# A change to a kernel

A Trainium2 kernel in raw Bass. Each change is traced through the code before it is run; then its result is given, and at the end why.

## The inputs

From the reference program:

~~~python
kernel_name = 'mk_gnn_preln_d1_gnn_r8_1869bc'
_drawn_inputs = setup_inputs
def setup_inputs(seed: int=0):
    np.random.seed(seed)
    _w = jnp.asarray
    def _rec_inputs():
        import jax
        import jax.numpy as jnp
        _gk = jax.random.key(seed)
        x = -0.0001006 + 1 * jax.random.normal(jax.random.fold_in(_gk, 1), (6250, 96), jnp.float32)
        src = jax.random.randint(jax.random.fold_in(_gk, 2), (200000,), 0, 6250, jnp.int32)
        dst = jnp.minimum((6250 * jax.random.uniform(jax.random.fold_in(_gk, 3), (200000,)) ** 2.0).astype(jnp.int32), 49999)
        _o = jnp.argsort(dst, stable=True)
        src = src[_o]
        dst = dst[_o]
        edge_attr_32 = 0.000196303 + 1.00016 * jax.random.normal(jax.random.fold_in(_gk, 11), (200000, 32), jnp.float32)
        return (x, src, dst, edge_attr_32)
    x, src, dst, edge_attr_32 = _rec_inputs()
    def _L0_gnn_setup():
        import jax, jax.numpy as jnp
        import numpy as np
        N, E = (6250, 100000)
        DIN = DOUT = 96
        DE = 32
        def _egnn_conv(x, src, dst, edge_attr, W_msg, W_edge, W_root, b):
            msg = x[src] @ W_msg + edge_attr @ W_edge
            agg = jax.ops.segment_max(msg, dst, num_segments=x.shape[0])
            agg = jnp.where(jnp.isneginf(agg), 0.0, agg)
            return agg + x @ W_root + b
        key = jax.random.key(seed)
        ks = jax.random.split(key, 10)
        rn = lambda k, sh, sc: jax.random.normal(k, sh, jnp.float32) * sc
        return {'X': rn(ks[0], (N, DIN), 1.0), 'edge_index': jax.random.randint(ks[1], (2, E), 0, N, jnp.int32), 'edge_attr': rn(ks[2], (E, DE), 1.0), 'W1_msg': rn(ks[3], (DIN, DOUT), DIN ** (-0.5)), 'W1_edge': rn(ks[4], (DE, DOUT), DE ** (-0.5)), 'W1_root': rn(ks[5], (DIN, DOUT), DIN ** (-0.5)), 'b1': jnp.zeros((DOUT,), jnp.float32), 'W2_msg': rn(ks[6], (DOUT, DOUT), DOUT ** (-0.5)), 'W2_edge': rn(ks[7], (DE, DOUT), DE ** (-0.5)), 'W2_root': rn(ks[8], (DOUT, DOUT), DOUT ** (-0.5)), 'b2': jnp.zeros((DOUT,), jnp.float32)}
    _L0_gnn_all = _L0_gnn_setup()
    _L0_gnn_in = {k: v for k, v in _L0_gnn_all.items() if k in ('W1_msg', 'W1_edge', 'W1_root', 'b1', 'W2_msg', 'W2_edge', 'W2_root', 'b2')}
    del _L0_gnn_all
    return {'x': x, 'src': src, 'dst': dst, 'edge_attr_32': edge_attr_32, 'L0_gnn_W1_msg': _L0_gnn_in['W1_msg'], 'L0_gnn_W1_edge': _L0_gnn_in['W1_edge'], 'L0_gnn_W1_root': _L0_gnn_in['W1_root'], 'L0_gnn_b1': _L0_gnn_in['b1'], 'L0_gnn_W2_msg': _L0_gnn_in['W2_msg'], 'L0_gnn_W2_edge': _L0_gnn_in['W2_edge'], 'L0_gnn_W2_root': _L0_gnn_in['W2_root'], 'L0_gnn_b2': _L0_gnn_in['b2']}
def setup_inputs(seed=0):
    import zlib
    import numpy as np
    out = dict(_drawn_inputs(seed))
    spreads = {'L0_gnn_b1': (0.0, 0.295), 'L0_gnn_b2': (0.0, 0.429)}
    factors = {}
    for name, (base, spread) in spreads.items():
        noise = np.random.default_rng([zlib.crc32(name.encode()), seed]).standard_normal(out[name].shape)
        drawn = base * np.exp(spread * noise) if base else spread * noise
        out[name] = jnp.asarray(drawn.astype(out[name].dtype))
    for name, factor in factors.items():
        out[name] = (out[name] * factor).astype(out[name].dtype)
    return out
~~~

## The kernel

This version passes the check below. Parts that the changes do not touch are left out, as marked.

~~~python
import concourse.bass as bass
from concourse import mybir
from contextlib import ExitStack
P = 128
N_NODES, N_EDGES, D, DE = 6250, 200000, 96, 32
NODE_CHUNK = 5
NODE_CHUNKS = 10
NODE_TILES = NODE_CHUNK * NODE_CHUNKS
NODE_ROWS = P * NODE_TILES
GROUP = 4
CHUNK_GROUPS = 7
CHUNK = GROUP * CHUNK_GROUPS
CHUNKS = 56
STEPS = CHUNK * CHUNKS
EDGE_ROWS = P * STEPS
ROUNDS = CHUNKS // 2
GROUPS = STEPS // GROUP
# ... lines 18 to 30 stand in the diff
    maxima_runs = maxima[0:EDGE_ROWS, :].rearrange("(p t) d -> p (t d)", p=P)
    y_runs = y_table.rearrange("(p k) d -> p (k d)", p=P)
    with ExitStack() as ctx:
        def sb(name, shape, dt=fp32):
# ... lines 35 to 54 stand in the diff
        signs = sb("signs", [P, SEARCH_COLS])
        row_f = sb("row_f", [P, SEARCH_COLS])
        row_i = sb("row_i", [P, SEARCH_COLS], i32)
        in_row = sb("in_row", [P, SEARCH_COLS])
        ends = sb("ends", [P, SEARCH_COLS])
        has_edges = sb("has_edges", [P, NODE_TILES])
        agg_row_f = sb("agg_row_f", [P, NODE_TILES])
        agg_row = sb("agg_row", [P, NODE_TILES], i32)
        agg_idx = sb("agg_idx", [P, 2, NODE_CHUNK], i32)
        agg = sb("agg", [P, 2, NODE_CHUNK * D])
# ... lines 65 to 72 stand in the diff
        w_edge_sb = sb("w_edge_sb", [P, 2, GROUP * D])
        bias_sb = sb("bias_sb", [P, 2, D])
        zero_row = sb("zero_row", [1, D])
        zero_state = sb("zero_state", [P, D])
        run_base_i = sb("run_base_i", [P, 1], i32)
        run_base = sb("run_base", [P, 1])
        dst_first = sb("dst_first", [P, 1])
        first_len = sb("first_len", [P, 1])
        goes_on = sb("goes_on", [P, 1])
        carry_cut = sb("carry_cut", [P, 1])
        one_segment = sb("one_segment", [P, 1])
        through = sb("through", [P, 1])
        through_cut = sb("through_cut", [P, D])
        through_cutT = sb("through_cutT", [D, P])
        patch_row_f = sb("patch_row_f", [P, 1])
        patch_row = sb("patch_row", [P, 1], i32)
        carryT = sb("carryT", [D, P + 1])
        patch_in = sb("patch_in", [P, D])
        patched = sb("patched", [P, D])
# ... lines 92 to 98 stand in the diff
        lastT_ps = psum[0:D, 3584:3584 + P]
        carry_ps = psum[:, 3584 + P:3584 + P + D]
        x_in = sem("x_in")
        ident_zeroed = sem("ident_zeroed")
        ident_ready = sem("ident_ready")
        blocks_zeroed = sem("blocks_zeroed")
        w_in = sem("w_in")
        zero_ready = sem("zero_ready")
        zero_stored = sem("zero_stored")
        search_in = sem("search_in")
        dst_in = sem("dst_in")
        pool_chain = sem("pool_chain")
        mids_ready = sem("mids_ready")
        signs_ready = sem("signs_ready")
        rows_found = sem("rows_found")
        rows_in = [sem(f"rows_in{b}") for b in range(SEARCH_COLS // SEARCH_BATCH)]
# ... lines 115 to 122 left out
        throughT_copied = sem("throughT_copied")
        patch_row_ready = sem("patch_row_ready")
        h_ready = sem("h_ready")
        hT_ready = sem("hT_ready")
        hT_copied = sem("hT_copied")
        node_ready = sem("node_ready")
        y_copied = sem("y_copied")
        y_stored = [sem("y_stored0"), sem("y_stored1")]
# ... lines 131 to 133 left out
        gathered = [sem(f"gathered{s}") for s in range(2 * CHUNK_GROUPS)]
        edge_ready = sem("edge_ready")
        same_ready = sem("same_ready")
        cut_ready = sem("cut_ready")
        msg_ready = sem("msg_ready")
        steps_done = sem("steps_done")
        maxima_stored = [sem("maxima_stored0"), sem("maxima_stored1")]
        lastT_ready = sem("lastT_ready")
        carryT_ready = sem("carryT_ready")
        carry_ready = sem("carry_ready")
        patch_in_ready = sem("patch_in_ready")
        patched_ready = sem("patched_ready")
# ... lines 146 to 153 stand in the diff
        def rounds(eng, layer, body):
            if layer == 0:
                body(0, 0)
                with eng.Fori(1, ROUNDS) as i:
                    body(i, i)
            else:
                with eng.Fori(0, ROUNDS) as i:
                    body(i, i + ROUNDS)
        def node_rounds(eng, stage, body):
            n = NODE_CHUNKS // 2
            if stage == 0:
                body(0, 0)
                with eng.Fori(1, n) as i:
                    body(i, i)
            else:
                with eng.Fori(0, n) as i:
                    body(i, i + n * stage)
        def past(n):
            return not (isinstance(n, int) and n < 1)
        def ring_chunk(half):
            return ring[:, half * CHUNK * D:(half + 1) * CHUNK * D]
        def ring_group(slot):
            return ring[:, slot * GROUP * D:(slot + 1) * GROUP * D]
        def ring_step(slot, j):
            at = (slot * GROUP + j) * D
            return ring[:, at:at + D]
# ... lines 180 to 186 stand in the diff
            sp.wait_ge(blocks_zeroed, 1)
            for layer in range(2):
# ... lines 189 to 200 stand in the diff
                                 .rearrange("a p c -> (a p) c")).then_inc(meta_in[half], 16)
                    if past(m):
                        sp.wait_ge(edge_ready, CHUNK_GROUPS * (2 * m + half - 1))
                    sp.dma_start(ea[:, half, :], ea_t[bass.ds(2 * i + half, 1), :, :]
# ... lines 205 to 217 stand in the diff
        def _(pool):
            links = [0]
            def link(ins):
                links[0] += 1
                ins.then_inc(pool_chain, 1)
                pool.wait_ge(pool_chain, links[0])
            link(pool.iota(node_id_i[:, :], pattern=[[1, SEARCH_COLS]], base=-1, channel_multiplier=NODE_TILES))
            link(pool.tensor_copy(node_id[:, :], node_id_i[:, :]))
# ... lines 226 to 231 stand in the diff
            pool.wait_ge(ident_zeroed, 1)
            pool.affine_select(out=ident[:, :], in_=ident[:, :], compare_op=ALU.not_equal, fill=1.0,
                               base=0, pattern=[[-1, P]], channel_multiplier=1).then_inc(ident_ready, 1)
            for b in range(SEARCH_COLS // SEARCH_BATCH):
                cols = slice(b * SEARCH_BATCH, (b + 1) * SEARCH_BATCH)
                pool.wait_ge(signs_ready, (b + 1) * SEARCH_BATCH)
                pool.tensor_scalar(row_f[:, cols], signs[:, cols], 0.5, SEARCH / 2,
                                   ALU.mult, ALU.add).then_inc(rows_found, 1)
                pool.wait_ge(rows_found, 2 * b + 1)
                pool.tensor_copy(row_i[:, cols], row_f[:, cols]).then_inc(rows_found, 1)
                pool.wait_ge(rows_found, 2 * b + 2)
                for k in range(b * SEARCH_BATCH, (b + 1) * SEARCH_BATCH):
                    pool.indirect_dma_start(
                        out=rows_sb[:, k, :], out_offset=None, in_=dst_rows[:, :],
                        in_offset=bass.IndirectOffsetOnAxis(ap=row_i[:, k:k + 1], axis=0),
                    ).then_inc(rows_in[b], 16)
            def gather_edges(layer):
                for half in range(2):
                    pool.wait_ge(y_stored[half], 16 * (NODE_CHUNKS // 2) * (layer + 1))
                def gather_round(i, m):
                    for half in range(2):
                        pool.wait_ge(meta_in[half], 16 * (m + 1))
                        if past(m):
                            pool.wait_ge(maxima_stored[half], 16 * m)
                            pool.wait_ge(steps_done, GROUP * (CHUNK_GROUPS * (2 * m + half - 1) + 1))
                        pool.nop(nofuse=True)
# ... lines 258 to 263 stand in the diff
                                    in_offset=bass.IndirectOffsetOnAxis(ap=meta_sb[:, half, t:t + 1], axis=0),
                                ).then_inc(gathered[slot], 16)
                rounds(pool, layer, gather_round)
            def patch_runs(layer):
                for half in range(2):
                    pool.wait_ge(maxima_stored[half], 16 * ROUNDS * (layer + 1))
                pool.wait_ge(patch_row_ready, 1)
                if layer:
                    pool.wait_ge(patch_stored, 16 * layer)
                pool.indirect_dma_start(
                    out=patch_in[:, :], out_offset=None, in_=maxima[:, :],
                    in_offset=bass.IndirectOffsetOnAxis(ap=patch_row[:, 0:1], axis=0),
                ).then_inc(patch_in_ready, 16)
                pool.wait_ge(patched_ready, layer + 1)
                pool.indirect_dma_start(
                    out=maxima[:, :], out_offset=bass.IndirectOffsetOnAxis(ap=patch_row[:, 0:1], axis=0),
# ... lines 280 to 282 left out
            def gather_aggregates(layer):
                pool.wait_ge(agg_rows_ready, 1)
                pool.wait_ge(zero_stored, 16)
                def agg_round(i, m):
                    n = m - NODE_CHUNKS // 2
                    for half in range(2):
                        wait_free(n, half)
                        pool.tensor_copy(agg_idx[:, half, :],
                                         agg_row[:, bass.ds((2 * i + half) * NODE_CHUNK, NODE_CHUNK)]
                                         ).then_inc(idx_ready, 1)
                        pool.wait_ge(idx_ready, 2 * n + half + 1)
                        pool.nop(nofuse=True)
                        for k in range(NODE_CHUNK):
                            pool.indirect_dma_start(
                                out=agg[:, half, k * D:(k + 1) * D], out_offset=None, in_=maxima[:, :],
                                in_offset=bass.IndirectOffsetOnAxis(ap=agg_idx[:, half, k:k + 1], axis=0),
# ... lines 299 to 305 stand in the diff
                    with pool.Fori(1, r) as i:
                        agg_round(i, i + r)
                else:
                    with pool.Fori(0, r) as i:
                        agg_round(i, i + 2 * r)
            for layer in range(2):
                gather_edges(layer)
                patch_runs(layer)
                gather_aggregates(layer)
        @block.scalar
        def _(act):
            act.wait_ge(search_in, 16)
            act.wait_ge(mids_ready, 1)
            for k in range(SEARCH_COLS):
                if k >= 2:
                    act.wait_ge(signs_ready, k - 1)
                nc.scalar.activation(junk_act[:, k % 2, :], row_last_sb[:, :], ACT.Sign, scale=-1.0,
                                     bias=node_mid[:, k:k + 1], accum_out=signs[:, k:k + 1]).then_inc(signs_ready, 1)
                if k == SEARCH_BATCH:
                    act.wait_ge(centred, 1)
                    nc.scalar.activation(squares, root_sb[:, :], ACT.Square).then_inc(squared, 1)
            act.wait_ge(var_ready, 1)
# ... lines 328 to 333 stand in the diff
                        n = 2 * m + half
# ... lines 335 to 352 stand in the diff
                rounds(act, layer, store_round)
            for layer in range(2):
                node_copies(layer)
                store_maxima(layer)
            for half in range(2):
                act.wait_ge(maxima_stored[half], 16 * ROUNDS * 2)
        @block.vector
        def _(dve):
            links = [0]
            def link(ins):
                links[0] += 1
                ins.then_inc(dve_chain, 1)
                dve.wait_ge(dve_chain, links[0])
            def tiles(ap):
                return ap.rearrange("p (k c) -> p k c", c=D)
            def per_tile(ap, n=NODE_TILES):
# ... lines 369 to 377 stand in the diff
            nc.vector.tensor_scalar(var, var, 1.0 / D, EPS, ALU.mult, ALU.add).then_inc(var_ready, 1)
# ... lines 379 to 387 stand in the diff
            link(nc.vector.tensor_scalar(one_segment[:, :], first_len[:, :], float(STEPS), None, ALU.is_equal))
            link(nc.vector.tensor_tensor(through[:, :], goes_on[:, :], one_segment[:, :], ALU.mult))
            link(nc.vector.tensor_scalar(through[:, :], through[:, :], -1.0, BIG, ALU.add, ALU.mult))
            nc.vector.tensor_copy(through_cut[:, :], through[:, 0:1].to_broadcast((P, D))).then_inc(through_ready, 1)
            link(nc.vector.scalar_tensor_tensor(patch_row_f[:, :], first_len[:, :], -1.0, run_base[:, :],
                                                ALU.add, ALU.add))
            nc.vector.tensor_copy(patch_row[:, :], patch_row_f[:, :]).then_inc(patch_row_ready, 1)
            link(nc.vector.memset(carryT[:, 0:1], 0.0))
            link(nc.vector.memset(zero_state[:, :], 0.0))
            def root_terms(stage, i, m):
                for half in range(2):
                    dve.wait_ge(node_ready, 2 * m + half + 1)
                    nc.vector.tensor_tensor(
                        tiles(root_sb[:, bass.ds((2 * i + half) * (NODE_CHUNK * D), NODE_CHUNK * D)]),
# ... lines 402 to 407 stand in the diff
                        dve.wait_ge(hT_ready, 2 * m + half - 1)
                    nc.vector.scalar_tensor_tensor(
                        tiles(h[:, half, :]),
                        tiles(root_sb[:, bass.ds((2 * i + half) * (NODE_CHUNK * D), NODE_CHUNK * D)]), 0.0,
# ... lines 412 to 417 stand in the diff
                        dve.wait_ge(rows_in[k // SEARCH_BATCH], 16 * SEARCH_BATCH)
                    ins = nc.vector.tensor_scalar(junk_dve[:, 0:SEARCH], rows_sb[:, k, :], node_id[:, k:k + 1],
                                                  0.0, ALU.is_le, ALU.add, accum_out=in_row[:, k:k + 1])
                    link(ins)
                link(nc.vector.scalar_tensor_tensor(ends[:, :], row_f[:, :], float(SEARCH), in_row[:, :],
                                                    ALU.mult, ALU.add))
                link(nc.vector.tensor_tensor(has_edges[:, :], ends[:, 1:], ends[:, 0:NODE_TILES], ALU.is_gt))
                link(nc.vector.scalar_tensor_tensor(agg_row_f[:, :], ends[:, 1:], -1.0 - EDGE_ROWS,
                                                    has_edges[:, :], ALU.add, ALU.mult))
                link(nc.vector.tensor_scalar(agg_row_f[:, :], agg_row_f[:, :], float(EDGE_ROWS), None, ALU.add))
                nc.vector.tensor_copy(agg_row[:, :], agg_row_f[:, :]).then_inc(agg_rows_ready, 1)
            def reduce_edges(layer):
                def edge_round(i, m):
                    for half in range(2):
                        dve.wait_ge(meta_in[half], 16 * (m + 1))
                        nc.vector.tensor_tensor(same[:, half, :], meta_sb[:, half, CHUNK:2 * CHUNK],
                                                meta_sb[:, half, CHUNK + 1:META], ALU.is_equal).then_inc(same_ready, 1)
                        dve.wait_ge(same_ready, 2 * m + half + 1)
                        nc.vector.tensor_scalar(cut[:, half, :], same[:, half, :], -1.0, BIG,
                                                ALU.add, ALU.mult).then_inc(cut_ready, 1)
                        dve.wait_ge(cut_ready, 2 * m + half + 1)
# ... lines 439 to 448 stand in the diff
                                prev = ring_step(0, before % (2 * CHUNK))
                                if past(GROUP * n + j):
                                    dve.wait_ge(steps_done, GROUP * n + j)
                                else:
# ... lines 453 to 459 stand in the diff
                dve.wait_ge(throughT_copied, 1)
                nc.vector.tensor_tensor_scan(carryT[:, 1:P + 1], through_cutT[:, :], lastT_ps, 0.0,
                                             ALU.add, ALU.max).then_inc(carryT_ready, 1)
                dve.wait_ge(carry_ready, layer + 1)
                dve.wait_ge(patch_in_ready, 16 * (layer + 1))
                nc.vector.scalar_tensor_tensor(patched[:, :], carry_ps, carry_cut[:, 0:1], patch_in[:, :],
                                               ALU.add, ALU.max).then_inc(patched_ready, 1)
            def update(stage):
                def update_round(i, m):
                    n = m - NODE_CHUNKS // 2
                    for half in range(2):
# ... lines 471 to 494 stand in the diff
                    with dve.Fori(1, r) as i:
                        update_round(i, i + 2 * r)
                else:
# ... lines 498 to 503 stand in the diff
            reduce_edges(1)
            carry_runs(1)
            update(2)
        @block.tensor
        def _(pe):
            pe.wait_ge(ident_ready, 1)
# ... lines 510 to 526 stand in the diff
                            pe.wait_ge(root_stored, n - 1)
                        for k in range(NODE_CHUNK):
                            for term in range(2):
                                last = nc.tensor.matmul(
                                    node_ps(half, term)[:, k * D:(k + 1) * D], hT[:, half, k * P:(k + 1) * P],
                                    w_node_sb[:, stage, term * D:(term + 1) * D], start=True, stop=True)
                        last.then_inc(node_ready, 1)
                node_rounds(pe, stage, product_round)
            def edge_products(layer):
# ... lines 536 to 550 stand in the diff
                if layer:
                    pe.wait_ge(patched_ready, layer)
                nc.tensor.transpose(lastT_ps, ring_step(2 * CHUNK_GROUPS - 1, GROUP - 1),
                                    ident[:, :]).then_inc(lastT_ready, 1)
                pe.wait_ge(carryT_ready, layer + 1)
                nc.tensor.transpose(carry_ps, carryT[:, 0:P], ident[0:D, 0:D]).then_inc(carry_ready, 1)
                pe.wait_ge(patched_ready, layer + 1)
            for layer in range(2):
                node_products(layer)
                edge_products(layer)
                carry_transposes(layer)
def kernel(**inputs):
    import numpy as np
    import concourse.bacc as bacc
    from concourse.bass_utils import run_bass_kernel_spmd
    def get(name):
        return np.asarray(inputs[name])
    x = np.zeros((NODE_ROWS, D), np.float32)
    x[:N_NODES] = get("x")
    src = np.zeros(EDGE_ROWS, np.int32)
    src[:N_EDGES] = get("src")
    dst = np.full(EDGE_ROWS, NODE_ROWS, np.int32)
    dst[:N_EDGES] = get("dst")
    ea = np.zeros((EDGE_ROWS, DE), np.float32)
    ea[:N_EDGES] = get("edge_attr_32")
    before = np.full(EDGE_ROWS, -1, np.int32)
    before.reshape(P, STEPS)[:, 1:] = dst.reshape(P, STEPS)[:, :-1]
    prev_last = np.full((P, 1), -1, np.int32)
    prev_last[1:, 0] = dst.reshape(P, STEPS)[:-1, -1]
    by_chunk = lambda a: a.reshape(P, CHUNKS, CHUNK).transpose(1, 0, 2)
# ... lines 581 to 589 stand in the diff
        "dst_rows": dst_rows,
        "row_last": dst_rows[:, -1].reshape(1, SEARCH),
        "w_node1": np.concatenate([get("L0_gnn_W1_msg"), get("L0_gnn_W1_root")], axis=1),
        "w_node2": np.concatenate([get("L0_gnn_W2_msg"), get("L0_gnn_W2_root")], axis=1),
        "w_edge1": get("L0_gnn_W1_edge"),
        "w_edge2": get("L0_gnn_W2_edge"),
        "bias1": get("L0_gnn_b1").reshape(1, D),
        "bias2": get("L0_gnn_b2").reshape(1, D),
    }
    arrays = {name: np.ascontiguousarray(a) for name, a in arrays.items()}
    nc = bacc.Bacc("TRN2", target_bir_lowering=False, num_devices=1)
# ... lines 601 to 607 stand in the diff
    return r.results[0]["out"][:N_NODES]
~~~

## The check

Each version is built for the chip and then run in the instruction-level simulator with its race detector on. The run must end, and the outputs must be finite and agree with the reference within bounds. A version can fail by a data race, a semaphore race, a deadlock, NaN or inf, wrong values, a read of memory that it has not written, or a refusal by the build. The simulator fills memory that was never written with NaN and refuses most reads of bytes that still belong to an earlier tile.

## Change 1, to the kernel above

~~~diff
--- before.py
+++ after.py
@@ -18,13 +18,15 @@
 SEARCH = 448
 SEARCH_COLS = NODE_TILES + 1
 SEARCH_BATCH = 17
+HOT = {1: 3, 3: 3, 5: 3}
+HOTS = len(HOT)
 META = 2 * CHUNK + 1
 assert SEARCH * SEARCH == EDGE_ROWS and SEARCH_COLS % SEARCH_BATCH == 0
 BIG = 3.4e38
 EPS = 1e-5
 SLOPE = 0.01
-def build(nc, x, meta, ea_t, dst_runs, prev_last, dst_rows, row_last, w_nodes, w_edges, biases, out):
-    fp32, i32 = mybir.dt.float32, mybir.dt.int32
+def build(nc, x, meta, hot_src, ea_t, dst_runs, prev_last, dst_rows, row_last, w_nodes, w_edges, biases, out):
+    fp32, bf16, i32 = mybir.dt.float32, mybir.dt.bfloat16, mybir.dt.int32
     ALU, ACT, AX = mybir.AluOpType, mybir.ActivationFunctionType, mybir.AxisListType
     y_table = nc.dram_tensor("y_table", (NODE_ROWS, D), fp32, kind="Internal").ap()
     maxima = nc.dram_tensor("maxima", (EDGE_ROWS + 1, D), fp32, kind="Internal").ap()
@@ -35,20 +37,32 @@
             return ctx.enter_context(nc.sbuf_tensor(name, shape, dt))
         def sem(name):
             return ctx.enter_context(nc.semaphore(name))
-        x_sb = sb("x_sb", [P, NODE_TILES * D])
         root_sb = sb("root_sb", [P, NODE_TILES * D])
         ring = sb("ring", [P, 2 * CHUNK * D])
-        squares = ring[:, 0:NODE_TILES * D]
+        x_sb = ring[:, 0:NODE_TILES * D]
+        squares = x_sb
         ea = sb("ea", [P, 2, CHUNK_GROUPS * P])
         meta_sb = sb("meta_sb", [P, 2, META], i32)
         same = sb("same", [P, 2, CHUNK])
         cut = sb("cut", [P, 2, CHUNK])
-        dst_sb = sb("dst_sb", [P, STEPS], i32)
+        y_parts = sb("y_parts", [P, 3, NODE_TILES * D], bf16)
+        dst_sb = y_parts[:, 0, 0:2 * STEPS].bitcast(i32)
+        dst_junk = y_parts[:, 1, 0:STEPS]
         prev_sb = sb("prev_sb", [P, 1], i32)
-        rows_sb = sb("rows_sb", [P, SEARCH_COLS, SEARCH], i32)
+        search_space = sb("search_space", [P, SEARCH_COLS * SEARCH], i32)
+        rows_sb = search_space[:, :].rearrange("p (k c) -> p k c", c=SEARCH)
+        wide = search_space[:, 0:(HOTS + 1) * NODE_TILES * P // 2].bitcast(bf16).rearrange(
+            "p (q k e) -> p q k e", k=NODE_TILES, e=P)
+        tile_no = wide[:, HOTS, :, :]
+        tile_row_i = sb("tile_row_i", [P, NODE_TILES], i32)
+        tile_row = sb("tile_row", [P, NODE_TILES], bf16)
+        hot_sb = sb("hot_sb", [P, 2, HOTS * P], i32)
+        hot_tile = sb("hot_tile", [P, 2, HOTS * P], bf16)
+        minus_base = sb("minus_base", [P, 1])
+        rest = sb("rest", [P, 2, NODE_CHUNK * D])
         row_last_sb = sb("row_last_sb", [P, SEARCH], i32)
         junk_act = sb("junk_act", [P, 2, SEARCH], mybir.dt.bfloat16)
-        junk_dve = sb("junk_dve", [P, STEPS], mybir.dt.bfloat16)
+        junk_dve = sb("junk_dve", [P, SEARCH], bf16)
         node_id_i = sb("node_id_i", [P, SEARCH_COLS], i32)
         node_id = sb("node_id", [P, SEARCH_COLS])
         node_mid = sb("node_mid", [P, SEARCH_COLS])
@@ -65,8 +79,8 @@
         h = sb("h", [P, 2, NODE_CHUNK * D])
         hT = sb("hT", [D, 2, NODE_CHUNK * P])
         y_sb = sb("y_sb", [P, 2, NODE_CHUNK * D])
-        pre = sb("pre", [P, 2, NODE_CHUNK * D])
-        res = sb("res", [P, 2, NODE_CHUNK * D])
+        x_again = rest
+        res = y_sb
         stats = sb("stats", [P, 4, NODE_TILES])
         ident = sb("ident", [P, P])
         w_node_sb = sb("w_node_sb", [D, 2, 2 * D])
@@ -92,7 +106,8 @@
         psum = ctx.enter_context(nc.psum_tensor("psum", [P, 8 * 512], fp32))
         def edge_bank(g):
             return psum[:, 512 * g:512 * g + GROUP * D]
-        hT_ps = psum[0:D, 0:NODE_CHUNK * P]
+        def hT_ps(half):
+            return psum[0:D, 3072 * half:3072 * half + NODE_CHUNK * P]
         def node_ps(half, term):
             bank = 2 + 2 * half + term
             return psum[:, 512 * bank:512 * bank + NODE_CHUNK * D]
@@ -146,8 +161,16 @@
         patch_stored = sem("patch_stored")
         idx_ready = sem("idx_ready")
         agg_in = [sem("agg_in0"), sem("agg_in1")]
-        pre_ready = sem("pre_ready")
-        act_ready = sem("act_ready")
+        updated = sem("updated")
+        x_again_in = [sem("x_again_in0"), sem("x_again_in1")]
+        hot_in = [sem("hot_in0"), sem("hot_in1")]
+        hot_tile_ready = sem("hot_tile_ready")
+        onehot_ready = sem("onehot_ready")
+        y_hi_ready = sem("y_hi_ready")
+        rest_ready = sem("rest_ready")
+        y_mid_ready = sem("y_mid_ready")
+        y_parts_ready = sem("y_parts_ready")
+        sum_ready = sem("sum_ready")
         res_ready = sem("res_ready")
         out_stored = [sem("out_stored0"), sem("out_stored1")]
         block = ctx.enter_context(nc.Block())
@@ -180,7 +203,7 @@
         @block.sync
         def _(sp):
             sp.dma_start(row_last_sb[:, :], row_last.to_broadcast((P, SEARCH))).then_inc(search_in, 16)
-            sp.dma_start(x_sb[:, :], x.rearrange("(p k) d -> p (k d)", p=P)).then_inc(x_in, 16)
+            sp.dma_start(x_sb, x.rearrange("(p k) d -> p (k d)", p=P)).then_inc(x_in, 16)
             for layer in range(2):
                 sp.dma_start(w_node_sb[:, layer, :], w_nodes[layer]).then_inc(w_in, 16)
                 sp.dma_start(bias_sb[:, layer, :], biases[layer].to_broadcast((P, D))).then_inc(w_in, 16)
@@ -189,12 +212,19 @@
                 for j in range(GROUP):
                     sp.dma_start(w_edge_sb[j * DE:(j + 1) * DE, layer, j * D:(j + 1) * D],
                                  w_edges[layer]).then_inc(w_in, 16)
-            sp.dma_start(dst_sb[:, :], dst_runs).then_inc(dst_in, 16)
+            sp.dma_start(dst_sb, dst_runs).then_inc(dst_in, 16)
             sp.dma_start(prev_sb[:, :], prev_last).then_inc(dst_in, 16)
             sp.wait_ge(zero_ready, 1)
             sp.dma_start(maxima[EDGE_ROWS:EDGE_ROWS + 1, :], zero_row[:, :]).then_inc(zero_stored, 16)
+            def load_hot(c, half):
+                sp.dma_start(hot_sb[:, half, :], hot_src[c, :, :].rearrange("a b c -> (a b) c")
+                             .to_broadcast((P, HOTS * P))).then_inc(hot_in[half], 16)
+            load_hot(slice(0, 1), 0)
             def load_round(i, m):
                 for half in range(2):
+                    if past(2 * m + half):
+                        sp.wait_ge(hot_tile_ready, 2 * m + half)
+                    load_hot(bass.ds(2 * i + half + 1, 1), 1 - half)
                     if past(m):
                         sp.wait_ge(steps_done, GROUP * CHUNK_GROUPS * (2 * m + half - 1))
                     sp.dma_start(meta_sb[:, half, :], meta[bass.ds(2 * i + half, 1), :, :]
@@ -205,13 +235,23 @@
                                  .rearrange("a p c -> (a p) c")).then_inc(ea_in[half], 16)
             rounds(sp, 0, load_round)
             rounds(sp, 1, load_round)
+            x_runs = x.rearrange("(p k) d -> p (k d)", p=P)
             out_runs = out.rearrange("(p k) d -> p (k d)", p=P)
+            sp.wait_ge(y_parts_ready, 2 * NODE_CHUNKS)
             def store_round(i, m):
+                for half in range(2):
+                    if past(i):
+                        sp.wait_ge(res_ready, 2 * i + half - 1)
+                    sp.dma_start(x_again[:, half, :],
+                                 x_runs[:, bass.ds((2 * i + half) * (NODE_CHUNK * D), NODE_CHUNK * D)]
+                                 ).then_inc(x_again_in[half], 16)
                 for half in range(2):
                     sp.wait_ge(res_ready, 2 * i + half + 1)
                     sp.dma_start(out_runs[:, bass.ds((2 * i + half) * (NODE_CHUNK * D), NODE_CHUNK * D)],
                                  res[:, half, :]).then_inc(out_stored[half], 16)
-            node_rounds(sp, 2, store_round)
+            store_round(0, 0)
+            with sp.Fori(1, NODE_CHUNKS // 2) as i:
+                store_round(i, i)
             for half in range(2):
                 sp.wait_ge(out_stored[half], 16 * (NODE_CHUNKS // 2))
         @block.gpsimd
@@ -226,6 +266,9 @@
             pool.tensor_scalar(node_mid[:, :], node_id[:, :], 0.5, None, ALU.add).then_inc(mids_ready, 1)
             link(pool.iota(run_base_i[:, :], pattern=[[0, 1]], base=0, channel_multiplier=STEPS))
             pool.tensor_copy(run_base[:, :], run_base_i[:, :]).then_inc(mids_ready, 1)
+            pool.tensor_scalar(minus_base[:, :], node_id[:, 0:1], 1.0, -1.0, ALU.add, ALU.mult).then_inc(mids_ready, 1)
+            link(pool.iota(tile_row_i[:, :], pattern=[[1, NODE_TILES]], base=0, channel_multiplier=0))
+            pool.tensor_copy(tile_row[:, :], tile_row_i[:, :]).then_inc(mids_ready, 1)
             pool.memset(w_edge_sb[:, :, :], 0.0).then_inc(blocks_zeroed, 1)
             pool.memset(zero_row[:, :], 0.0).then_inc(zero_ready, 1)
             pool.memset(ident[:, :], 0.0).then_inc(ident_zeroed, 1)
@@ -258,6 +301,8 @@
                         for g in range(CHUNK_GROUPS):
                             slot = half * CHUNK_GROUPS + g
                             for j in range(GROUP):
+                                if HOT.get(g) == j:
+                                    continue
                                 t = g * GROUP + j
                                 pool.indirect_dma_start(
                                     out=ring_step(slot, j), out_offset=None, in_=y_table[:, :],
@@ -299,7 +344,7 @@
                             ).then_inc(agg_in[half], 16)
                 def wait_free(n, half):
                     if past(n):
-                        pool.wait_ge(pre_ready, 2 * n + half - 1)
+                        pool.wait_ge(updated, 2 * n + half - 1)
                 r = NODE_CHUNKS // 2
                 if layer == 0:
                     agg_round(0, r)
@@ -328,6 +373,12 @@
             nc.scalar.activation(stats[:, 2, :], stats[:, 1, :], ACT.Sqrt).then_inc(std_ready, 1)
             act.wait_ge(throughT_ready, 1)
             nc.scalar.copy(through_cutT[:, :], lastT_ps).then_inc(throughT_copied, 1)
+            act.wait_ge(mids_ready, 3)
+            def place_hot(half):
+                nc.scalar.activation(hot_tile[:, half, :], hot_sb[:, half, :], ACT.Identity,
+                                     bias=minus_base[:, 0:1]).then_inc(hot_tile_ready, 1)
+            act.wait_ge(hot_in[0], 16)
+            place_hot(0)
             def node_copies(stage):
                 def copy_round(i, m):
                     for half in range(2):
@@ -335,18 +386,26 @@
                         act.wait_ge(hT_ready, n + 1)
                         if past(m):
                             act.wait_ge(node_ready, n - 1)
-                        nc.scalar.copy(hT[:, half, :], hT_ps).then_inc(hT_copied, 1)
+                        nc.scalar.copy(hT[:, half, :], hT_ps(half)).then_inc(hT_copied, 1)
+                    for half in range(2):
+                        n = 2 * m + half
+                        cols = bass.ds((2 * i + half) * (NODE_CHUNK * D), NODE_CHUNK * D)
                         act.wait_ge(node_ready, n + 1)
                         if past(m):
                             act.wait_ge(y_stored[half], 16 * m)
+                            act.wait_ge(rest_ready, n - 1)
                         nc.scalar.copy(y_sb[:, half, :], node_ps(half, 0)).then_inc(y_copied, 1)
                         act.wait_ge(y_copied, n + 1)
-                        act.dma_start(y_runs[:, bass.ds((2 * i + half) * (NODE_CHUNK * D), NODE_CHUNK * D)],
-                                      y_sb[:, half, :]).then_inc(y_stored[half], 16)
+                        act.dma_start(y_runs[:, cols], y_sb[:, half, :]).then_inc(y_stored[half], 16)
+                        nc.scalar.copy(y_parts[:, 0, cols], y_sb[:, half, :]).then_inc(y_hi_ready, 1)
                 node_rounds(act, stage, copy_round)
             def store_maxima(layer):
                 def store_round(i, m):
                     for half in range(2):
+                        act.wait_ge(hot_in[1 - half], 16 * (m + 1 + half))
+                        if past(2 * m + half):
+                            act.wait_ge(onehot_ready, HOTS * (2 * m + half))
+                        place_hot(1 - half)
                         act.wait_ge(steps_done, CHUNK * (2 * m + half + 1))
                         act.dma_start(maxima_runs[:, bass.ds((2 * i + half) * (CHUNK * D), CHUNK * D)],
                                       ring_chunk(half)).then_inc(maxima_stored[half], 16)
@@ -369,9 +428,9 @@
                 return ap.unsqueeze(2).to_broadcast((P, n, D))
             mean, var, std, rstd = (stats[:, s, :] for s in range(4))
             dve.wait_ge(x_in, 16)
-            link(nc.vector.tensor_reduce(mean, tiles(x_sb[:, :]), axis=AX.X, op=ALU.add))
+            link(nc.vector.tensor_reduce(mean, tiles(x_sb), axis=AX.X, op=ALU.add))
             link(nc.vector.tensor_scalar(mean, mean, 1.0 / D, None, ALU.mult))
-            nc.vector.tensor_tensor(tiles(root_sb[:, :]), tiles(x_sb[:, :]), per_tile(mean),
+            nc.vector.tensor_tensor(tiles(root_sb[:, :]), tiles(x_sb), per_tile(mean),
                                     ALU.subtract).then_inc(centred, 1)
             dve.wait_ge(squared, 1)
             link(nc.vector.tensor_reduce(var, tiles(squares), axis=AX.X, op=ALU.add))
@@ -379,9 +438,9 @@
             dve.wait_ge(std_ready, 1)
             link(nc.vector.reciprocal(rstd, std))
             dve.wait_ge(dst_in, 32)
-            dve.wait_ge(mids_ready, 2)
+            dve.wait_ge(mids_ready, 4)
             link(nc.vector.tensor_copy(dst_first[:, :], dst_sb[:, 0:1]))
-            link(nc.vector.tensor_scalar(junk_dve[:, :], dst_sb[:, :], dst_first[:, 0:1], 0.0, ALU.is_equal,
+            link(nc.vector.tensor_scalar(dst_junk, dst_sb, dst_first[:, 0:1], 0.0, ALU.is_equal,
                                          ALU.add, accum_out=first_len[:, :]))
             link(nc.vector.tensor_tensor(goes_on[:, :], prev_sb[:, :], dst_first[:, :], ALU.is_equal))
             link(nc.vector.tensor_scalar(carry_cut[:, :], goes_on[:, :], -1.0, BIG, ALU.add, ALU.mult))
@@ -402,6 +461,18 @@
                         tiles(node_ps(half, 1)),
                         bias_sb[:, stage, :].unsqueeze(1).to_broadcast((P, NODE_CHUNK, D)),
                         ALU.add).then_inc(root_stored, 1)
+            def split_y(i, m):
+                for half in range(2):
+                    n = 2 * m + half
+                    cols = bass.ds((2 * i + half) * (NODE_CHUNK * D), NODE_CHUNK * D)
+                    dve.wait_ge(y_hi_ready, n + 1)
+                    nc.vector.tensor_tensor(rest[:, half, :], y_sb[:, half, :], y_parts[:, 0, cols],
+                                            ALU.subtract).then_inc(rest_ready, 1)
+                    dve.wait_ge(rest_ready, n + 1)
+                    nc.vector.tensor_copy(y_parts[:, 1, cols], rest[:, half, :]).then_inc(y_mid_ready, 1)
+                    dve.wait_ge(y_mid_ready, n + 1)
+                    nc.vector.tensor_tensor(y_parts[:, 2, cols], rest[:, half, :], y_parts[:, 1, cols],
+                                            ALU.subtract).then_inc(y_parts_ready, 1)
             def norm_round(i, m):
                 for half in range(2):
                     if past(m):
@@ -412,6 +483,13 @@
                         per_tile(stats[:, 3, bass.ds((2 * i + half) * NODE_CHUNK, NODE_CHUNK)], NODE_CHUNK),
                         ALU.max, ALU.mult).then_inc(h_ready, 1)
                 root_terms(0, i, m)
+                split_y(i, m)
+            def build_onehot(q, half, built):
+                dve.wait_ge(hot_tile_ready, built)
+                nc.vector.tensor_tensor(
+                    wide[:, q, :, :],
+                    hot_tile[:, half, q * P:(q + 1) * P].unsqueeze(1).to_broadcast((P, NODE_TILES, P)),
+                    tile_no, ALU.is_equal).then_inc(onehot_ready, 1)
             def find_ends():
                 for k in range(SEARCH_COLS):
                     if k % SEARCH_BATCH == 0:
@@ -439,10 +517,11 @@
                         for g in range(CHUNK_GROUPS):
                             slot = half * CHUNK_GROUPS + g
                             n = CHUNK_GROUPS * (2 * m + half) + g
-                            dve.wait_ge(gathered[slot], 16 * GROUP * (m + 1))
+                            dve.wait_ge(gathered[slot], 16 * (GROUP - (g in HOT)) * (m + 1))
                             dve.wait_ge(edge_ready, n + 1)
-                            nc.vector.tensor_tensor(ring_group(slot), ring_group(slot), edge_bank(g),
-                                                    ALU.add).then_inc(msg_ready, 1)
+                            own = GROUP * D if g not in HOT else HOT[g] * D
+                            nc.vector.tensor_tensor(ring_group(slot)[:, 0:own], ring_group(slot)[:, 0:own],
+                                                    edge_bank(g)[:, 0:own], ALU.add).then_inc(msg_ready, 1)
                             dve.wait_ge(msg_ready, n + 1)
                             for j in range(GROUP):
                                 before = slot * GROUP + j - 1
@@ -453,7 +532,10 @@
                                     prev = zero_state[:, :]
                                 nc.vector.scalar_tensor_tensor(
                                     ring_step(slot, j), prev, cut[:, half, g * GROUP + j:g * GROUP + j + 1],
-                                    ring_step(slot, j), ALU.add, ALU.max).then_inc(steps_done, 1)
+                                    edge_bank(g)[:, j * D:(j + 1) * D] if HOT.get(g) == j else ring_step(slot, j),
+                                    ALU.add, ALU.max).then_inc(steps_done, 1)
+                            if g in HOT:
+                                build_onehot(list(HOT).index(g), 1 - half, 2 * m + half + 2)
                 rounds(dve, layer, edge_round)
             def carry_runs(layer):
                 dve.wait_ge(lastT_ready, layer + 1)
@@ -471,24 +553,24 @@
                         cols = bass.ds((2 * i + half) * (NODE_CHUNK * D), NODE_CHUNK * D)
                         c = 2 * n + half
                         dve.wait_ge(agg_in[half], 16 * NODE_CHUNK * (n + 1))
-                        nc.vector.tensor_tensor(pre[:, half, :], agg[:, half, :], root_sb[:, cols],
-                                                ALU.add).then_inc(pre_ready, 1)
-                        dve.wait_ge(pre_ready, c + 1)
+                        nc.vector.tensor_tensor(agg[:, half, :], agg[:, half, :], root_sb[:, cols],
+                                                ALU.add).then_inc(sum_ready, 1)
+                        dve.wait_ge(sum_ready, c + 1)
                         if stage == 1:
                             dve.wait_ge(hT_ready, 2 * m + half - 1)
                         nc.vector.scalar_tensor_tensor(
-                            h[:, half, :], pre[:, half, :], SLOPE, pre[:, half, :],
-                            ALU.mult, ALU.max).then_inc(h_ready if stage == 1 else act_ready, 1)
+                            h[:, half, :], agg[:, half, :], SLOPE, agg[:, half, :],
+                            ALU.mult, ALU.max).then_inc(updated, 1)
                         if stage == 2:
-                            dve.wait_ge(act_ready, 2 * i + half + 1)
-                            free_res(i, half)
-                            nc.vector.tensor_tensor(res[:, half, :], h[:, half, :], x_sb[:, cols],
+                            dve.wait_ge(updated, c + 1)
+                            dve.wait_ge(x_again_in[half], 16 * (i + 1))
+                            if past(i):
+                                dve.wait_ge(out_stored[half], 16 * i)
+                            nc.vector.tensor_tensor(res[:, half, :], h[:, half, :], x_again[:, half, :],
                                                     ALU.add).then_inc(res_ready, 1)
                     if stage == 1:
                         root_terms(1, i, m)
-                def free_res(i, half):
-                    if past(i):
-                        dve.wait_ge(out_stored[half], 16 * i)
+                        split_y(i, m)
                 r = NODE_CHUNKS // 2
                 if stage == 2:
                     update_round(0, 2 * r)
@@ -498,6 +580,9 @@
                     node_rounds(dve, stage, update_round)
             node_rounds(dve, 0, norm_round)
             find_ends()
+            link(nc.vector.tensor_copy(tile_no, tile_row[:, :].unsqueeze(2).to_broadcast((P, NODE_TILES, P))))
+            for q in range(HOTS):
+                build_onehot(q, 0, 1)
             reduce_edges(0)
             carry_runs(0)
             update(1)
@@ -510,17 +595,23 @@
             pe.wait_ge(w_in, 16 * (4 + 2 * GROUP))
             pe.wait_ge(through_ready, 1)
             nc.tensor.transpose(lastT_ps, through_cut[:, :], ident[:, :]).then_inc(throughT_ready, 1)
+            pe.wait_ge(throughT_copied, 1)
             def node_products(stage):
                 def product_round(i, m):
                     for half in range(2):
                         n = 2 * m + half
-                        pe.wait_ge(h_ready, n + 1)
-                        if past(n):
-                            pe.wait_ge(hT_copied, n)
+                        if stage == 0:
+                            pe.wait_ge(h_ready, n + 1)
+                        else:
+                            pe.wait_ge(updated, n - NODE_CHUNKS + 1)
+                        if past(m):
+                            pe.wait_ge(hT_copied, n - 1)
                         for k in range(NODE_CHUNK):
-                            last = nc.tensor.transpose(hT_ps[:, k * P:(k + 1) * P],
+                            last = nc.tensor.transpose(hT_ps(half)[:, k * P:(k + 1) * P],
                                                        h[:, half, k * D:(k + 1) * D], ident[:, :])
                         last.then_inc(hT_ready, 1)
+                    for half in range(2):
+                        n = 2 * m + half
                         pe.wait_ge(hT_copied, n + 1)
                         if past(m):
                             pe.wait_ge(y_copied, n - 1)
@@ -536,15 +627,26 @@
                 for_nodes = NODE_CHUNKS * (layer + 1)
                 pe.wait_ge(y_copied, for_nodes)
                 pe.wait_ge(root_stored, for_nodes)
+                pe.wait_ge(y_parts_ready, for_nodes)
                 def edge_round(i, m):
                     for half in range(2):
                         pe.wait_ge(ea_in[half], 16 * (m + 1))
                         for g in range(CHUNK_GROUPS):
                             n = CHUNK_GROUPS * (2 * m + half) + g
                             if past(n - CHUNK_GROUPS + 1):
-                                pe.wait_ge(msg_ready, n - CHUNK_GROUPS + 1)
-                            nc.tensor.matmul(edge_bank(g), ea[:, half, g * P:(g + 1) * P],
-                                             w_edge_sb[:, layer, :], start=True, stop=True).then_inc(edge_ready, 1)
+                                pe.wait_ge(steps_done, GROUP * (n - CHUNK_GROUPS + 1))
+                            last = nc.tensor.matmul(edge_bank(g), ea[:, half, g * P:(g + 1) * P],
+                                                    w_edge_sb[:, layer, :], start=True, stop=g not in HOT)
+                            if g in HOT:
+                                j, q = HOT[g], list(HOT).index(g)
+                                pe.wait_ge(onehot_ready, HOTS * (2 * m + half) + q + 1)
+                                for k in range(NODE_TILES):
+                                    for part in range(3):
+                                        last = nc.tensor.matmul(
+                                            edge_bank(g)[:, j * D:(j + 1) * D], wide[:, q, k, :],
+                                            y_parts[:, part, k * D:(k + 1) * D],
+                                            start=False, stop=(k, part) == (NODE_TILES - 1, 2))
+                            last.then_inc(edge_ready, 1)
                 rounds(pe, layer, edge_round)
             def carry_transposes(layer):
                 pe.wait_ge(steps_done, STEPS * (layer + 1))
@@ -581,9 +683,13 @@
     meta = np.concatenate([by_chunk(src), by_chunk(before)[:, :, :1], by_chunk(dst)], axis=2)
     ea_t = ea.reshape(P, CHUNKS, CHUNK_GROUPS, GROUP, DE).transpose(1, 3, 4, 2, 0)
     dst_rows = dst.reshape(SEARCH, SEARCH)
+    hot_steps = [GROUP * g + j for g, j in HOT.items()]
+    hot_src = src.reshape(P, CHUNKS, CHUNK)[:, :, hot_steps].transpose(1, 2, 0).reshape(CHUNKS, 1, HOTS * P)
+    hot_src = np.concatenate([hot_src, hot_src[:1]])
     arrays = {
         "x_rows": x,
         "meta": meta,
+        "hot_src": hot_src,
         "ea_t": ea_t.reshape(CHUNKS, GROUP * DE, CHUNK_GROUPS * P),
         "dst_runs": dst.reshape(P, STEPS),
         "prev_last": prev_last,
@@ -601,7 +707,7 @@
     ap = {name: nc.dram_tensor(name, a.shape, mybir.dt.from_np(a.dtype), kind="ExternalInput").ap()
           for name, a in arrays.items()}
     out = nc.dram_tensor("out", (NODE_ROWS, D), mybir.dt.float32, kind="ExternalOutput").ap()
-    build(nc, ap["x_rows"], ap["meta"], ap["ea_t"], ap["dst_runs"], ap["prev_last"], ap["dst_rows"],
+    build(nc, ap["x_rows"], ap["meta"], ap["hot_src"], ap["ea_t"], ap["dst_runs"], ap["prev_last"], ap["dst_rows"],
           ap["row_last"], [ap["w_node1"], ap["w_node2"]], [ap["w_edge1"], ap["w_edge2"]],
           [ap["bias1"], ap["bias2"]], out)
     r = run_bass_kernel_spmd(nc, [arrays], core_ids=[0])
~~~

### Trace

1. Hunks in order.
- Constants: HOT `{1:3,3:3,5:3}`, bf16.
- SBUF: `x_sb` and `squares` become `ring` columns; `y_parts` also holds `dst_sb` and `dst_junk`; `search_space` holds `rows_sb` and `wide`; `hot_sb`, `hot_tile`, `minus_base`, `tile_row` and `rest` are new; `junk_dve` shrinks; `x_again = rest`, `res = y_sb`.
- PSUM: `hT_ps(half)`.
- Semaphores: `pre_ready` and `act_ready` go, eleven names come.
- SP: `load_hot`, `x_again` loads. Pool: two constants, hot gathers skipped, `updated` replaces `pre_ready`.
- ACT: `place_hot`, two loops in `copy_round`, bf16 high part.
- DVE: `split_y`, `build_onehot`, narrower message add, hot step from PSUM, in-place `agg`.
- PE: `throughT_copied` wait, paired transposes, later bank wait, 150 one-hot matmuls per hot group. Host: `hot_src`.

2. Does SBUF fit? Bytes per partition: `root_sb` 19200, `ring` 21504, `ea` 7168, meta/same/cut 904, `y_parts` 28800, `search_space` 91392: 168968. `tile_row*` 300, `hot_sb` 3072, `hot_tile` 1536, `rest` 3840, `row_last_sb` and junks 4480: 182196. Node id, search and aggregate-row arrays about 2272; `agg`, `h`, `y_sb` 11520; `hT` 5120; `stats` 800; `ident` 512; weights and bias 5376; zero rows 768; carry buffers 2180: about 210750. Single-column tiles add a few hundred even when padded. The Trainium skill (SBUF) gives about 208 KiB, 212992. It fits by roughly 2 KB.

3. Alias bounds. `x_sb` needs 4800 of 5376 ring columns. `dst_sb` needs 3136 bf16 of 4800. `wide` is 4*50*128 = 25600 bf16 = 12800 int32 of 22848. All are inside, and offsets stay 4-byte aligned.

4. Do aliases overwrite live data? `squares` is written after ACT waits for `centred`, carried by the last read of `x_sb`. `dst_sb` reads finish under `link` before DVE emits any `h_ready`; ACT first writes `y_parts[:,0]` after `hT_ready` and `node_ready`, which follow `h_ready`. `tile_no` is written after `find_ends`, whose reads are each linked. These orders hold.

5. One-hot arithmetic. `node_id[:,0]` is 50p-1, so `minus_base` is -50p. `hot_tile` is src-50p; integers to 256 are exact in bf16, and larger ones cannot round into 0..49. `tile_no` holds k, matching row p*50+k of `y_runs`. The matmul contracts over node partition p, M = 128 edges, N = 96. Host steps 7, 15, 23 are `GROUP*g+3`. The three bf16 parts keep about 24 bits of y, with exact residuals, so the gather is reproduced closely.

6. PSUM accumulation. The fp32 matmul starts bank g over 384 columns; the bf16 ones use `start=False` on 288:384, so they add there once. No other `start=True` enters that bank in between. `stop=False` leaves columns 0:288 without a closing flag; does that matter? The Trainium skill (PSUM) says `last_mm` has no observable effect on hardware, and that hardware allows a synchronised read of a partial sum. `last.then_inc(edge_ready, 1)` sits on the final matmul, and matmuls complete in order.

7. Bank reuse. PE waits `steps_done >= 4*(n-6)`; for n=7 that is 4, all of group 0; for n=8 it is 8, including the PSUM read of hot step 3. The last n behaves alike. In a hot group the message add reads only 0:288. The hot step has one PSUM tensor input, as VectorE allows.

8. `hT_ps(1)` spans 3072:3712, banks 6 and 7, and its last block equals `lastT_ps`. Can the startup copy collide? PE now waits `throughT_copied`. After layer 0, PE waits `patched_ready` before stage 1, after both carry reads. Bank 6 is `edge_bank(6)`; PE reached `steps_done >= STEPS` before carry, and in the other direction it waited `hT_copied`. Closed.

9. Node pipeline, m=0: transposes 0 and 1, then hT_copied 1 and 2, products. m=1: n=2 waits hT_copied 1, n=3 waits 2. ACT hT copies wait node_ready 1 and 2, both given in round 0. `y_sb` waits `y_stored` 16 and `rest_ready` n-1, from DVE's round-0 `split_y`, which needs only ACT's round-0 high copies. Stage 1 m=5: n=10 waits `updated >= 1`; c=0 gives it. No cycle appears.

10. Hot loads, numbering load L for chunk L. SP at 2m+half = L-1 waits `hot_tile_ready >= L-1`, covering placement L-2 in the same buffer. L=1 needs none; L=2 waits 1. ACT waits `hot_in[1]` 16(m+1) for odd L and `hot_in[0]` 16(m+2) for even L; these counts match. Only one load per buffer semaphore is in flight. Index 56 is the appended copy of chunk 0, used by layer 1; the last load, L=112, exists too.

11. One-hots: DVE waits `hot_tile_ready` 2m+half+2 = L+1. ACT overwrites `hot_tile` after `onehot_ready >= 3(L-1)`. `wide[:, q]` is rebuilt after DVE waited `edge_ready n+1`, so PE finished that q. PE waits 3*chunk+q+1: for chunk 0 that is 1,2,3 from initial builds; for chunk 56, 169, built during chunk 55. ACT places L before waiting for chunk L-1's steps, so DVE is not starved.

12. Skipped gathers: DVE waits 48 or 64 per round per slot, matching three or four DMAs. Could the hot step overwrite a ring cell still being stored? The other gathers of that slot are issued after `maxima_stored[half]`, and DVE waits for them, so the store is over.

13. Is `rest` free for `x_again`? SP waits `y_parts_ready` 20, all splits of both stages. At i=1 half 0 it waits `res_ready >= 1`, round 0's reader. `res = y_sb`: the last y DMA is behind `y_stored`, gathers, steps and `agg_in`; the ACT reader is behind `y_hi_ready`. `out_stored[half] >= 16*i` guards later writes.

14. `agg` in place: Pool waits `updated >= 2n+half-1`, the op after the last read. `updated` runs 1..10 then 11..20 with c+1; `sum_ready` likewise. `mids_ready` receives four Pool increments; ACT's 3 covers `minus_base`, DVE's 4 covers `tile_row`, in Pool queue order.

15. Operands: activation reads int32 as the `Sign` call on `row_last_sb` did; bf16 pairs feed the new matmuls; no GpSimd operand is in PSUM. Reused `rest` writes lie behind later waits on `node_ready`, which depend on later DVE work.

16. No fault was found. The riskiest access is the hot step's read of `edge_bank(g)`, ordered by `last.then_inc(edge_ready, 1)` and the `steps_done` wait in PE. SBUF room is narrow. The forecast is a pass.

Verdict before the run: it passes the check (chance of passing: 83 in 100).

### Result

The version passed the check.

## Why change 1 passed

A near version failed with a data race:

~~~text
RaceCondition: Single-core race (core 0)
WRITE(hot_sb) without proper synchronization with prior op WRITE(hot_sb) that updates hot_in0 to 16, but this WRITE only waited on hot_in0 >= 0. Both are SDMA packets (numbered per (queue, engine) ring, over the whole run, in the order their producers registered them): prior is packets on HWDGE queue of SP (qSPDynamicHW) engines 0,1,2,3,4,5,6,7,8,9,10,11,12,13,14,15 (#17 on engine 0); current is packets on HWDGE queue of SP (qSPDynamicHW) engines 0,1,2,3,4,5,6,7,8,9,10,11,12,13,14,15 (#21 on engine 0): same ring (engine 0), but no packet from #17 up to (not including) #21 carries DMB or WB, an [cut]
[cut]
~~~

From that version to this one:

~~~diff
--- before.py
+++ after.py
@@ -223,5 +223,5 @@
             def load_round(i, m):
                 for half in range(2):
-                    if past(m):
+                    if past(2 * m + half):
                         sp.wait_ge(hot_tile_ready, 2 * m + half)
                     load_hot(bass.ds(2 * i + half + 1, 1), 1 - half)
~~~

The easiest place to break is the third hot load. `load_hot(slice(0, 1), 0)` fills half 0 of `hot_sb`. In the peeled `body(0, 0)`, half 0 loads chunk 1 into half 1, then half 1 loads chunk 2 back into half 0. That write must follow both the landing of load 0 and ACT's read of it.

`if past(2 * m + half)` is true at value 1, so SP waits `hot_tile_ready` for 1. ACT gives that increment from `place_hot(0)`, after `act.wait_ge(hot_in[0], 16)`, so both orders hold. Later, load L waits for L-1 placements, which include placement L-2, the last reader of that half.

The near version tested `past(m)`, false for both halves at m = 0. Chunk 2's load then had no wait, and the message names exactly two writes of `hot_sb`, the earlier raising `hot_in0` to 16, the later having waited only for 0. The deciding rule is in the Trainium skill's DMA page: two DMAs on one queue are not ordered, and only the full completion increment shows that the data landed. The message agrees: the same ring did not help. The missing wait also left ACT's read of chunk 0 unprotected; that consequence was not run.

On a chip. No chip run of this version is shown, and a pass in the simulator leaves that open.

The trace in hindsight. The forecast was right. Step 10 decided it: "L=2 waits 1" is the wait that the near version lacked, and its general count covers placement L-2.

Step 14 is false in one phrase: `updated` is called "the op after the last read", but the `scalar_tensor_tensor` that raises it is itself the last reader of `agg`; its completion increment still protects the next gather. Step 1 miscounts the semaphores: the diff adds ten names, not eleven, from `updated` to `sum_ready`. It also says that `squares` becomes `ring` columns, though it already was; only `x_sb` moves there. Neither slip touches the forecast.

The SBUF sum recounts to 210744 bytes before the single-column tiles, and the build's success settles the narrow room. The simulator pass also settles, for the checker, the doubt over `stop=False` columns read from a bank. Step 15 rested partly on the earlier `Sign` call reading int32.

To carry over. When a double-buffered DMA load is moved one chunk ahead with a preload, test the peeled first round for each half: the first reuse of a buffer can fall inside round 0, where a guard on the round number alone skips the wait.
